# A change to a kernel

A Trainium2 kernel in raw Bass. Each change is traced through the code before it is run; then its result is given, and at the end why.

## The inputs

From the reference program:

~~~python
kernel_name = 'mk_macaron_d1_jaxref_r8_72c62c'
~~~

The reference program's inputs, by name, type and shape:

~~~text
L0_attn_x: float32 [4, 512, 256]
L0_attn_wq_codes: float32 [256, 2048]
L0_attn_wq_scales: float32 [8, 2048]
L0_attn_bq: float32 [2048]
L0_attn_wk_codes: float32 [256, 2048]
L0_attn_wk_scales: float32 [8, 2048]
L0_attn_bk: float32 [2048]
L0_attn_wv_codes: float32 [256, 2048]
L0_attn_wv_scales: float32 [8, 2048]
L0_attn_bv: float32 [2048]
L0_attn_wo_codes: float32 [2048, 256]
L0_attn_wo_scales: float32 [64, 256]
L0_attn_bo: float32 [256]
L0_ffn_router_w: float32 [16, 256]
L0_ffn_gate_w: float32 [16, 256, 128]
L0_ffn_up_w: float32 [16, 256, 128]
L0_ffn_down_w: float32 [16, 128, 256]
L0_ffn_shared_gate_w: float32 [256, 256]
L0_ffn_shared_up_w: float32 [256, 256]
L0_ffn_shared_down_w: float32 [256, 256]
~~~

## The kernel

This version passes the check below. Parts that the changes do not touch are left out, as marked.

~~~python
from contextlib import ExitStack
import concourse.bass as bass
from concourse import mybir
P = 128
F32 = mybir.dt.float32
F32R = mybir.dt.float32r
BF16 = mybir.dt.bfloat16
F16 = mybir.dt.float16
I32 = mybir.dt.int32
U32 = mybir.dt.uint32
ALU = mybir.AluOpType
ACT = mybir.ActivationFunctionType
# ... lines 13 to 16 left out
B, S, D = 4, 512, 256
NTOK = B * S
NT = NTOK // P
KT = D // P
H, HD = 16, 128
QB = S // P
NE, TOPK, FE, FS = 16, 2, 128, 256
HG = 4
NG = H // HG
UNITS = B * H
# ... lines 27 to 32 left out
REGION = NTOK + P
# ... lines 34 to 38 left out
W_SH = KT * 2 * FS + (FS // P) * D
W_EX = KT * 2 * FE + D
# ... lines 41 to 49 left out
PARTS_G = 4 * HG
# ... lines 51 to 66 left out
O_SH = O_XT + 2 * KT * NTOK
# ... lines 68 to 80 left out
        self.t, self.at = tensor, start
# ... lines 82 to 85 left out
class Steps:
    def __init__(self, eng, sem):
        self.eng, self.sem, self.n = eng, sem, 0
    def did(self, ins):
        ins.then_inc(self.sem, 1)
        self.n += 1
    def settle(self):
        self.eng.wait_ge(self.sem, self.n)
    def link(self, ins):
        self.did(ins)
        self.settle()
class Views:
    pass
SEMAPHORES = (
    "cst_in rw_in rw tri b_in bo_in bo bias w_hi w_lo e_in dv av pool_steps "
    "pre_in pre_mul pre_out "
    "rstd0 rstda rstd1 ve0 vea ve1 lnact xn_act0 xn_acta xn_act1 xn_dve0 xn_dvea xn_dve1 xn_pool1 "
    "xt0 xta xt1 xt_hi0 xt_hia xt_hi1 xt_lo0 xt_loa xt_lo1 "
    "lg0 lg1 lg_sb rk_sb l_read0 l_read1 hot0 hot1 e2 rank0 rank1 cnt pos0 pos1 posp "
# ... lines 105 to 108 left out
    "wprep q k v s o y q_hi q_lo k_hi k_lo v_hi v_lo max exp sums rsum p_a p_b cast_pool o_hi o_lo y_add sh_out sh_in"
).split()
def build(nc, t):
    with ExitStack() as ctx:
# ... lines 113 to 121 left out
        R = sb("R", [P, R_WORDS], F32R)
# ... lines 123 to 130 left out
        m.mv = sb("mv", [P, NT, 2])
        m.ln = sb("ln", [P, 2, 4, QB])
        m.rstd = sb("rstd", [P, 2, NT])
        m.rw = sb("rw", [P, KT, 2, NE], F32R)
# ... lines 135 to 153 left out
        m.bank = [ctx.enter_context(nc.psum_tensor(f"bank{i}", [P, 512], F32)) for i in range(8)]
# ... lines 155 to 159 left out
        m.xT = R[:, O_XT:O_SH].rearrange("p (l k n) -> p l k n", l=2, k=KT)
# ... lines 161 to 167 left out
        m.xsT = c.cut(2 * 2 * 2 * KT * P).rearrange("p (b l j n) -> p b l j n", b=2, l=2, j=2)
        m.hrT = c.cut(2 * 2 * 2 * P).rearrange("p (b l n) -> p b l n", b=2, l=2)
        c = Carver(R, O_Z)
        m.Wv = c.cut(2 * 2 * KT * HG * HD).rearrange("p (g l k n) -> p g l k n", g=2, l=2, k=KT)
        m.V = c.cut(2 * 2 * QB * HG * HD).rearrange("p (i l b n) -> p i l b n", i=2, l=2, b=QB)
        m.Wh = c.cut(HG * 3 * 2 * PART).rearrange("p (h a l n) -> p h a l n", h=HG, a=3, l=2)
# ... lines 174 to 183 left out
        m.xna = Yw[:, TOPK * QB * D:2 * TOPK * QB * D].rearrange("p (b t d) -> p b t d", b=2, t=QB)
# ... lines 185 to 190 left out
        m.rwT = Pw[:, 2 * P:2 * P + KT * NE].rearrange("p (k e) -> p k e", k=KT)
# ... lines 192 to 205 left out
        m.lg_sb = c.cut(2 * QB * NE)
        m.rk_sb = c.cut(QB * NE)
# ... lines 208 to 248 left out
def shared_banks(f, step):
    return (6, 0) if f == 0 and step < EARLY[0] else (0, 6)
def shared_place(m, f, k):
    if k < 2 * EARLY[f]:
        return m.sg_first[:, k % 2].rearrange("p (i d) -> p i d", i=2)
    return m.sg_later[:, k % 2]
LANDING = {(0, 0): 0, (0, 2): 2, (0, 3): 3, (1, 0): 0, (1, 1): 1}
def landing(m, f, b, k, i):
    if (f, b) in LANDING:
        q, half = LANDING[f, b], i % 2
        at = q * S + half * D
        return m.xT[:, k, i // 2, at:at + D].bitcast(F32)
    if (f, b) == (1, B - 1):
        return m.yx[:, k, i, :]
    return m.yb[:, 0, k, i, :]
def s_bank(m, qb):
    return m.bank[2 + qb]
def halves(a):
    return a.rearrange("p (i d) -> p i d", i=2)
def batch_of(u):
# ... lines 269 to 275 stand in the diff
END = {2: ("Ta", 1, 1), 3: ("V", 5), 4: ("V", 7), 6: ("Ta", 2, 1), 7: ("V", 9), 8: ("V", 11),
       10: ("Ta", 3, 1), 11: ("V", 13), 12: ("V", 15)}
END.update({t: ("V", t + 3) for t in range(13, 53)})
# ... lines 279 to 285 stand in the diff
CHOSEN = {59: 0, 62: 1}
RSTD = {u + 1: x for u, x in list(STATS.items()) + list(STATS_END.items())}
def weight_work():
    work = {1: [("o", 0, 0)], 2: [("o", 0, 1)], 3: [("o", 0, 2)], 4: [("o", 0, 3)]}
    for g in range(1, NG):
        first = 16 * g
        for hh in range(HG):
            at = 4 + hh // 2 if g == 1 else first - 8 + hh // 2
            work.setdefault(at, []).append(("v", g, hh))
        for hh in range(HG):
            work.setdefault(first - HG + hh, []).extend([("q", g, hh), ("k", g, hh)])
        for hh in range(HG):
            work.setdefault(first + max(0, hh - 1), []).append(("o", g, hh))
    return work
WEIGHTS_AT = weight_work()
FETCH_LAST = {1: (0, 1, 2), 2: (3, 4, 5), 3: (6, 7)}
BIAS_O = {18: (0,), 19: (1, 2), 20: (3,)}
# ... lines 303 to 306 left out
PIECES = 4
def part_of(kind, g, hh):
    return g * PARTS_G + {"v": hh, "q": HG + 2 * hh, "k": HG + 2 * hh + 1, "o": 3 * HG + hh}[kind]
# ... lines 310 to 313 left out
def sync_program(nc, sp, t, m, s):
# ... lines 315 to 323 left out
    sp.dma_start(m.rwT[:], t["router"].rearrange("p (k e) -> p k e", k=KT)).then_inc(s["rw_in"], 16)
# ... lines 325 to 332 left out
    def empty_piece(i):
        e, n = i // PIECES, P // PIECES
        r0, rows = e * REGION + i % PIECES * (REGION // PIECES), REGION // PIECES
        sp.dma_start(m.xs_dram[1][r0:r0 + rows, :].rearrange("(p a) d -> p (a d)", p=n),
# ... lines 337 to 339 left out
    def flip(u, half):
        sp.wait_ge(s["p_a"], QB * u + 2 * half + 2)
        sp.wait_ge(s["p_b"], QB * u + 2 * half + 2)
# ... lines 343 to 397 left out
    for n in range(4, 3 * HG):
# ... lines 399 to 404 left out
    for u in range(UNITS):
# ... lines 406 to 409 left out
        for kind, g, hh in WEIGHTS_AT.get(u + 1, ()):
            part(part_of(kind, g, hh))
        if u == 11:
            sp.wait_ge(s["comb0"], B)
            sp.wait_ge(s["xta"], KT * B)
# ... lines 415 to 429 left out
        if u == 61:
            sp.wait_ge(s["o"], UNITS - 4)
# ... lines 432 to 435 left out
    sp.wait_ge(s["cast_pool"], 8 * (UNITS - 1))
    sp.dma_start(m.sh_words, m.sh_dram).then_inc(s["sh_in"], 16)
    sp.wait_ge(s["k"], UNITS)
    sp.wait_ge(s["q"], UNITS)
    sp.wait_ge(s["y"], UNITS - 3)
    expert(8)
    sp.wait_ge(s["s"], 4 * UNITS)
    expert(12)
    sp.wait_ge(s["y"], UNITS - 2)
    expert(9)
    sp.wait_ge(s["o"], UNITS)
    for e in (13, 14, 15, 5, 6, 7):
        expert(e)
    sp.wait_ge(s["y"], UNITS - 1)
    expert(10)
    sp.wait_ge(s["y"], UNITS)
# ... lines 452 to 462 left out
def pool_program(nc, pool, m, s):
    rows_of = lambda q: m.rows[:, QB * q:QB * q + QB, :]
    def to_experts(f, q, k):
        for i in range(QB):
            n = QB * q + i
            nc.gpsimd.indirect_dma_start(
                out=m.xs_dram[f], out_offset=bass.IndirectOffsetOnAxis(ap=m.pos[:, k, n:n + 1], axis=0),
                in_=rows_of(q)[:, i, :], in_offset=None).then_inc(s["scat0" if q < QB - 1 else "scat_3"], 16)
# ... lines 471 to 487 left out
    for q in range(QB):
# ... lines 489 to 492 left out
        if q == QB - 1:
            pool.wait_ge(s["behind"], 1)
            pool.wait_ge(s["xt_hi0"], KT * QB)
# ... lines 496 to 499 left out
    st = Steps(pool, s["pool_steps"])
    pool.wait_ge(s["b_in"], 16)
    nc.gpsimd.tensor_scalar(m.bias[:, 0, :], m.bias[:, 0, :], SM_SCALE, None, ALU.mult).then_inc(s["bias"], 1)
    nc.gpsimd.tensor_scalar(m.bias[:, 2, :], m.bias[:, 2, :], P_SCALE, None, ALU.mult).then_inc(s["bias"], 1)
    values = [("v", 0, i) for i in range(HG)]
    others = [(a, 0, i) for i in range(HG) for a in "qk"]
    def scaled(kind, g, hh):
# ... lines 507 to 509 left out
        if kind == "q":
            st.link(nc.gpsimd.tensor_scalar(scales, scales, SM_SCALE, None, ALU.mult))
        st.link(nc.gpsimd.tensor_tensor(codes, codes, scales, ALU.mult))
    def halved(kind, g, hh):
        codes = m.raw[:, 0, part_of(kind, g, hh) % 4, :]
        if kind == "v":
            wait(pool, s["v"], 16 * g - 16)
            hi, lo = (m.Wv[:, g % 2, l, :, hh * HD:(hh + 1) * HD] for l in range(2))
            src = codes.rearrange("p (k n) -> p k n", k=KT)
# ... lines 519 to 556 left out
    for j in range(TOPK * QB):
        fetch(0, 1, j)
        if j < HG - 1:
            halved(*values[j + 1])
        else:
            weights(*others[j - HG + 1])
    stored(0, 2)
    pool.wait_ge(s["gu"], 6)
    for j in range(TOPK * QB):
        fetch(0, 2, j)
        if j < HG - 1:
            weights(*others[HG + 1 + j])
    def normalize(q):
        pool.wait_ge(s["rstd1"], q + 1)
        for i in range(QB * q, QB * q + QB):
            nc.gpsimd.tensor_scalar(m.rows[:, i, :], m.X[:, i, :], m.mv[:, i, 0:1], m.rstd[:, 0, i:i + 1],
                                    ALU.subtract, ALU.mult).then_inc(s["xn_pool1"], 1)
        pool.wait_ge(s["xn_pool1"], QB * (q + 1))
    rank = m.rk_sb.rearrange("p (t e) -> p t e", e=NE).unsqueeze(1).broadcast_to([P, TOPK, QB, NE])
    def positions(q):
        g, hot = nc.gpsimd, m.hot[:, q % 2]
        pool.wait_ge(s["rk_sb"], q + 1)
        st.link(g.tensor_tensor(hot, hot, rank, ALU.mult))
        for n in (8, 4, 2, 1):
            st.link(g.tensor_tensor(hot[:, :, :, 0:n], hot[:, :, :, 0:n], hot[:, :, :, n:2 * n], ALU.add))
        g.tensor_copy(m.pos[:, :, QB * q:QB * q + QB], hot[:, :, :, 0]).then_inc(s["posp"], 1)
    def place(q, k, i):
        n = QB * q + i
        nc.gpsimd.indirect_dma_start(
            out=m.xs_dram[1], out_offset=bass.IndirectOffsetOnAxis(ap=m.pos[:, k, n:n + 1], axis=0),
            in_=rows_of(q)[:, i, :], in_offset=None).then_inc(s["scat0" if q < QB - 1 else "scat_3"], 16)
# ... lines 588 to 590 left out
    for t in range(1, UNITS + 1):
# ... lines 592 to 599 left out
        for b in BIAS_O.get(t, ()):
# ... lines 601 to 604 left out
            nc.gpsimd.tensor_tensor(xb, xb, m.bo.unsqueeze(1).broadcast_to([P, QB, D]), ALU.add).then_inc(s["bo"], 1)
# ... lines 606 to 630 left out
    pool.wait_ge(s["y_add"], UNITS // 4)
    place(2, 0, 1)
    pool.wait_ge(s["xt_hi1"], KT * QB)
# ... lines 634 to 664 left out
def act_program(nc, act, t, m, s):
    X, bank = m.X, m.bank
    lnact = [0]
    def rstd(ph, q):
        ln = m.ln[:, q % 2]
        act.wait_ge(s[f"ve{ph}"], q + 1 - (ph == "a"))
        nc.scalar.activation(ln[:, 1, :], ln[:, 0, :], ACT.Ln).then_inc(s["lnact"], 1)
        lnact[0] += 1
        act.wait_ge(s["lnact"], lnact[0])
        nc.scalar.activation(ln[:, 1, :], ln[:, 1, :], ACT.Exp, scale=-0.5).then_inc(s["lnact"], 1)
        lnact[0] += 1
    def normalize(ph, q, dst, tiles):
        act.wait_ge(s[f"rstd{ph}"], q + 1)
        for i in tiles:
            nc.scalar.activation(dst[:, i, :], X[:, QB * q + i, :], ACT.Identity,
                                 bias=m.rstd[:, 1, QB * q + i:QB * q + i + 1],
                                 scale=m.rstd[:, 0, QB * q + i:QB * q + i + 1]).then_inc(s[f"xn_act{ph}"], 1)
    def xt_hi(ph, q, kt, bk):
        act.wait_ge(s[f"xt{ph}"], KT * q + kt + 1)
        if ph == "a" and q in (2, 3):
            act.wait_ge(s["comb0"], q + 1)
        nc.scalar.activation(m.xT[:, 0, kt, q * S:(q + 1) * S], bank[bk][:], ACT.Copy).then_inc(s[f"xt_hi{ph}"], 1)
    rows_of = lambda q: m.rows[:, QB * q:QB * q + QB, :]
    split = iter(range(NCHUNK))
    def split_hi(count):
        for _, c in zip(range(count), split):
            act.wait_ge(m.staged[c % STAGES], 16 * (c // STAGES + 1))
            nc.scalar.activation(chunk_place(m, c)[0], m.stg[c % STAGES], ACT.Copy).then_inc(s["w_hi"], 1)
# ... lines 693 to 696 left out
    def shared_hi(f, k):
        act.wait_ge(s["h"], 2 * QB * f + k + 1)
        wait(act, s["dn"], 2 * QB * f + 2 * (k // 2))
        nc.scalar.activation(halves(m.hT[:, k % 2, 0, :]), shared_place(m, f, k), ACT.Copy).then_inc(s["h_hi"], 1)
    def tiles(f):
        for p in range(-1, NPAIR + 2):
            if p + 1 < NPAIR:
# ... lines 704 to 706 left out
                nc.scalar.activation(m.xsT[:, b, 0].rearrange("p j n -> p (j n)"), bank[b][:], ACT.Copy)\
# ... lines 708 to 714 left out
            if 0 <= p - 1 < NPAIR:
# ... lines 716 to 718 left out
                nc.scalar.activation(m.hrT[:, b, 0, :], bank[4 + b][:, 0:2 * P], ACT.Copy)\
                    .then_inc(s["r_hhi"], 1)
            if 0 <= p - 2:
# ... lines 722 to 724 left out
                nc.scalar.activation(m.dnb[:, b], bank[6 + p % 2][:], ACT.Copy).then_inc(s["r_ev"], 1)
# ... lines 726 to 728 left out
    def xt_his(ph, q, bk):
        for kt in range(KT):
            xt_hi(ph, q, kt, bk + kt)
    nc.scalar.preload_act_table_set("natural_log_exp_and_others")
    rstd(0, 0)
    normalize(0, 0, rows_of(0), (0, 1))
    act.wait_ge(s["rw_in"], 16)
    nc.scalar.activation(m.rw[:, :, 0, :], m.rwT[:], ACT.Copy).then_inc(s["rw"], 1)
    xt_his(0, 0, 0)
    rstd(0, 1)
    for r0 in range(2 * FIRST_RUN * P, NR * P, REGION):
        r1 = min(r0 + REGION, NR * P)
        nc.scalar.dma_start(m.y_tiles[r0:r1, :].rearrange("(p a) d -> p (a d)", p=P),
                            t["empty"][:, 0:(r1 - r0) // P * D]).then_inc(s["blank"], 16)
    normalize(0, 1, rows_of(1), range(QB))
    xt_his(0, 1, 0)
    rstd(0, 2)
    split_hi(3)
    normalize(0, 2, rows_of(2), range(QB))
    xt_his(0, 2, 0)
    rstd(0, 3)
    normalize(0, 3, rows_of(3), range(QB))
# ... lines 751 to 762 left out
    tiles(0)
    xna = lambda b: m.xna[:, b % 2]
# ... lines 765 to 768 left out
    normalize("a", 0, xna(0), (2, 3))
# ... lines 770 to 778 left out
    def v_hi(n, bk=0):
        act.wait_ge(s["v"], n + 1)
        wait(act, s["o"], 4 * (n // 4) - 4)
        nc.scalar.activation(m.V[:, n // 4 % 2, 0, n % 4, :], bank[bk][:], ACT.Copy).then_inc(s["v_hi"], 1)
    def qk_hi(bk, dst, name, u, which):
        h = HG * group_of(u) + u % HG
        act.wait_ge(s[name], u + 1)
        wait(act, s["s"], 4 * u)
        nc.scalar.activation(dst[:, 0, :], bank[bk][:], ACT.Identity, bias=m.bias[:, which, h:h + 1],
                             scale=1.0).then_inc(s[f"{name}_hi"], 1)
    def exp_(u, qb):
        act.wait_ge(s["max"], 4 * u + (qb + 1))
        wait(act, s["rsum"], 2 * (u - 1) + qb // 2 + 1)
        nc.scalar.activation(s_bank(m, qb)[:], s_bank(m, qb)[:], ACT.Exp, bias=m.mx[:, qb:qb + 1], scale=1.0,
                             accum_out=m.sm[:, qb:qb + 1]).then_inc(s["exp"], 1)
    def scaled(u, half):
        done = 4 * u + 2 * half + 2
        pair = slice(2 * half, 2 * half + 2)
        act.wait_ge(s["exp"], done)
        nc.scalar.activation(m.sm[:, pair], m.sm[:, pair], ACT.Copy, scale=1.0 / P_SCALE).then_inc(s["sums"], 1)
    def p_a(u, qb):
        act.wait_ge(s["rsum"], 2 * u + qb // 2 + 1)
        wait(act, m.flipped[qb // 2], 16 * u)
        nc.scalar.activation(m.planes[:, qb, 0, :], s_bank(m, qb)[:], ACT.Copy, scale=m.ri[:, qb:qb + 1])\
            .then_inc(s["p_a"], 1)
    def o_hi(u):
        h = HG * group_of(u) + u % HG
        act.wait_ge(s["o"], u + 1)
# ... lines 807 to 826 stand in the diff
    v_hi(0, 0)
    v_hi(1, 1)
    exp_(0, 0)
    exp_(0, 1)
    scaled(0, 0)
    p_a(0, 0)
    p_a(0, 1)
    exp_(0, 2)
    exp_(0, 3)
    scaled(0, 1)
    qk_hi(1, m.qT, "q", 1, 0)
    p_a(0, 2)
    p_a(0, 3)
# ... lines 840 to 859 stand in the diff
            exp_(u, 2)
            exp_(u, 3)
            scaled(u, 1)
        if u + 1 < UNITS:
            qk_hi(0, m.kT, "k", u + 1, 1)
# ... lines 865 to 877 stand in the diff
    shared(1, 0)
    shared_hi(1, 0)
    shared(1, 1)
    shared_hi(1, 1)
    shared(1, 2)
    choice_weights(1)
    shared(1, 3)
    shared_hi(1, 2)
    shared_hi(1, 3)
    tiles(1)
    for k in range(2 * EARLY[1], 2 * QB):
        shared(1, k)
        shared_hi(1, k)
def dve_program(nc, dve, m, s):
    X, bank = m.X, m.bank
    v_ = nc.vector
    st = Steps(dve, s["dv"])
    te3 = lambda a: a.rearrange("p (t e) -> p t e", e=NE)
    def block_statistics(q, i):
        st.did(v_.bn_stats(m.stats[:, i, :], X[:, QB * q + i, :]))
    def statistics(ph, q):
# ... lines 899 to 901 left out
    def all_blocks(q):
        st.settle()
        for i in range(QB):
            st.did(v_.bn_aggr(m.mv[:, QB * q + i, :], m.stats[:, i, :]))
        st.settle()
    def variance(ph, q):
        v_.tensor_scalar(m.ln[:, q % 2, 0, :], m.mv[:, QB * q:QB * q + QB, 1], LN_EPS, None, ALU.add)\
            .then_inc(s[f"ve{ph}"], 1)
    lnact = [0]
    def rstd(ph, q):
        ve, r0, a, b = (m.ln[:, q % 2, i, :] for i in range(4))
        tiles = slice(QB * q, QB * q + QB)
        lnact[0] += 2
        dve.wait_ge(s["lnact"], lnact[0])
        dve.wait_ge(s[f"ve{ph}"], q + 1 - (ph == "a"))
        st.link(v_.scalar_tensor_tensor(out=a, in0=ve, scalar=-0.5, in1=r0, op0=ALU.mult, op1=ALU.mult))
        st.link(v_.tensor_tensor(b, a, r0, ALU.mult))
# ... lines 919 to 924 stand in the diff
        st.link(v_.tensor_scalar(ve, m.mv[:, tiles, 1], LN_EPS, None, ALU.add))
        st.link(v_.tensor_scalar(a.bitcast(I32), ve.bitcast(I32), 1, None, ALU.logical_shift_right))
        st.link(v_.tensor_scalar(r0.bitcast(I32), a.bitcast(I32), -1.0, ROOT_SEED, ALU.mult, ALU.add))
        for new in (r0, r0, m.rstd[:, 0, tiles]):
            st.link(v_.scalar_tensor_tensor(out=a, in0=ve, scalar=-0.5, in1=r0, op0=ALU.mult, op1=ALU.mult))
            st.link(v_.tensor_tensor(b, a, r0, ALU.mult))
            st.link(v_.scalar_tensor_tensor(out=new, in0=b, scalar=1.5, in1=r0, op0=ALU.add, op1=ALU.mult))
        v_.scalar_tensor_tensor(out=m.rstd[:, 1, tiles], in0=m.mv[:, tiles, 0], scalar=-1.0,
                                in1=m.rstd[:, 0, tiles], op0=ALU.mult, op1=ALU.mult).then_inc(s[f"rstd{ph}"], 1)
    def normalize(ph, q, dst, tiles):
        for i in tiles:
            n = QB * q + i
            v_.tensor_scalar(dst[:, i, :], X[:, n, :], m.mv[:, n, 0:1], m.rstd[:, 0, n:n + 1],
                             ALU.subtract, ALU.mult).then_inc(s[f"xn_dve{ph}"], 1)
    def xt_lo(ph, q, kt, bk):
        dve.wait_ge(s[f"xt_hi{ph}"], KT * q + kt + 1)
        part = m.xT[:, :, kt, q * S:(q + 1) * S]
        v_.tensor_tensor(part[:, 1], bank[bk][:], part[:, 0].bitcast(F32), ALU.subtract)\
            .then_inc(s[f"xt_lo{ph}"], 1)
# ... lines 944 to 953 left out
    def best_two(f, q, L):
        if f == 1 and q < 2:
            dve.wait_ge(s["lg_sb"], q + 1)
# ... lines 957 to 960 left out
        for i in range(QB):
            st.did(v_.max(m.top[:, i, :], m.lg[:, i, :]))
    def marked(f, q):
# ... lines 964 to 966 left out
        st.settle()
        for i in range(QB):
            st.did(v_.max_index(m.idx[:, i, :], m.top[:, i, :], m.lg[:, i, :]))
        st.did(v_.tensor_tensor(m.dl[:, 0, QB * q:QB * q + QB], m.top[:, :, 1], m.top[:, :, 0], ALU.subtract))
        st.settle()
        best = m.idx[:, :, 0:TOPK].rearrange("p t k -> p k t").unsqueeze(3).broadcast_to([P, TOPK, QB, NE])
        st.link(v_.tensor_tensor(hot, iota, best, ALU.is_equal))
        v_.tensor_tensor(m.A[:, 1 + QB * q:1 + QB * q + QB, :], hot[:, 0], hot[:, 1], ALU.add)\
            .then_inc(s[f"hot{f}"], 1)
    def positions(f, q, rank):
        hot = m.hot[:, q % 2]
        dve.wait_ge(s[f"rank{f}"], q + 1)
        st.link(v_.tensor_tensor(hot, hot, rank.unsqueeze(1).broadcast_to([P, TOPK, QB, NE]), ALU.mult))
# ... lines 980 to 985 left out
    def counted(f, cnt):
        dve.wait_ge(s["cnt"], f + 1)
        for q in (2, 3):
            st.did(v_.reduce_sum(count[:, q, :], cnt[:, 0:QB * (q + 1), :].rearrange("p t e -> p e t"), AX_X))
        st.settle()
    def behind():
        st.link(v_.scalar_tensor_tensor(out=m.own, in0=m.iota, scalar=c1[:, C_FILL:C_FILL + 1],
                                        in1=count[:, QB - 1, :], op0=ALU.is_equal, op1=ALU.mult))
        st.link(v_.reduce_sum(m.tt[:, 0:1], m.own, AX_X))
        v_.tensor_scalar(m.fill[:], m.tt[:, 0:1], c1[:, C_FILL + 1:C_FILL + 2], float(D), ALU.add, ALU.mult)\
            .then_inc(s["behind"], 1)
    def shifts():
        at = ahead
        st.link(v_.tensor_tensor(at, cum, length, ALU.subtract))
        st.link(v_.scalar_tensor_tensor(out=at, in0=at, scalar=float(P), in1=m.begin[:, 0:SEG], op0=ALU.mult,
                                        op1=ALU.subtract))
        last = SEG - NE
        st.did(v_.tensor_copy(m.shift[:, 0:1], at[:, 0:1]))
        st.did(v_.tensor_tensor(m.shift[:, 1:NE], at[:, 1:NE], at[:, last:SEG - 1], ALU.subtract))
        st.did(v_.tensor_tensor(m.shift[:, NE:SEG], at[:, NE:SEG], at[:, 0:last], ALU.subtract))
    def needs(f, cnt):
        flat = m.hot[:].rearrange("p a b c d -> p (a b c d)")
        cube = [P, B, RUNS, NE]
        for q in range(2):
            st.did(v_.reduce_sum(count[:, q, :], cnt[:, 0:QB * (q + 1), :].rearrange("p t e -> p e t"), AX_X))
        st.settle()
        st.link(v_.tensor_tensor(count, count, base.unsqueeze(1).broadcast_to([P, B, NE]), ALU.add))
# ... lines 1013 to 1016 left out
        st.link(v_.tensor_tensor(ends, ends, cum.unsqueeze(1).broadcast_to([P, B, SEG]), ALU.mult))
# ... lines 1018 to 1023 left out
        v_.tensor_scalar(m.need[:], stores[0:1, :], 16.0, float(PUT_F * f), ALU.mult, ALU.add).then_inc(s["need"], 1)
    def in_tiles(f, k, q):
        tokens = slice(QB * q, QB * q + QB)
# ... lines 1027 to 1031 left out
        st.settle()
# ... lines 1033 to 1035 left out
        st.link(v_.tensor_tensor(over, over, m.shift[:].unsqueeze(1).broadcast_to([P, QB, SEG]), ALU.mult))
        st.link(v_.reduce_sum(m.skipped, over, AX_X))
        v_.tensor_tensor(m.gpos[:, k, tokens], m.pos[:, k, tokens], m.skipped, ALU.add).then_inc(s["gpos"], 1)
    def tables(f):
        past, off = m.tt[:, 0:1], m.tt[:, 1:2]
        st.did(v_.tensor_copy(m.upto[:, 0], count[:, 2]))
        st.link(v_.tensor_scalar(m.upto[:, 1:3], count[:, 2:4], float(P - 1), None, ALU.add))
        st.link(v_.tensor_scalar(m.upto, m.upto, 7, None, ALU.logical_shift_right))
        st.did(v_.scalar_tensor_tensor(out=by_run(m.begin[:, 0:SEG])[:, 1:RUNS], in0=m.upto[:, 0:RUNS - 1], scalar=float(P),
                                       in1=base.unsqueeze(1).broadcast_to([P, RUNS - 1, NE]), op0=ALU.mult, op1=ALU.add))
        st.did(v_.tensor_copy(length[:, 0:NE], m.upto[:, 0]))
        st.link(v_.tensor_tensor(by_run(length)[:, 1:RUNS], m.upto[:, 1:RUNS], m.upto[:, 0:RUNS - 1], ALU.subtract))
        st.did(v_.tensor_tensor_scan(cum, m.one[:, 0:SEG], length, 0.0, ALU.mult, ALU.add))
        st.link(v_.tensor_tensor(ahead, m.begin[:, 1:SEG + 1], m.begin[:, 0:SEG], ALU.subtract))
        st.link(v_.scalar_tensor_tensor(out=ahead, in0=length, scalar=float(-P), in1=ahead, op0=ALU.mult, op1=ALU.add))
        st.link(v_.tensor_scalar(m.shift, cum, c1[:, C_T:C_T + 1], None, ALU.is_le))
        st.did(v_.reduce_sum(past, m.shift, AX_X))
        st.link(v_.tensor_tensor(ahead, m.shift, ahead, ALU.mult))
        st.link(v_.reduce_sum(m.tt[:, 3:4], ahead, AX_X))
        v_.tensor_scalar(off, m.tt[:, 3:4], c1[:, C_T + 1:C_T + 2], float(SPARE), ALU.add, ALU.min)\
# ... lines 1056 to 1058 left out
        at = TABLE[0]
        v_.tensor_copy(m.toff[:], bank[2][0:1, at:at + NPAIR]).then_inc(s[f"toff{f}"], 1)
        v_.tensor_copy(m.words[:], bank[2][0:1, at + NPAIR:TABLE[1]]).then_inc(s[f"toff{f}"], 1)
    def choice_weights(f):
        e2, a = m.dl[:, 1, :], m.dl[:, 2, :]
        dve.wait_ge(s["e2"], f + 1)
        st.link(v_.tensor_scalar(a, e2, 2.0, 2.0, ALU.mult, ALU.add))
        st.link(v_.reciprocal(m.wt[:, 0, :], a))
        st.link(v_.tensor_tensor(m.wt[:, 1, :], m.wt[:, 0, :], e2, ALU.mult))
# ... lines 1068 to 1070 left out
    def shared_mul(f, k):
        dve.wait_ge(s["silu"], 2 * QB * f + k + 1)
        sg = shared_place(m, f, k)
        v_.tensor_tensor(sg, halves(bank[shared_banks(f, k // 2)[0] + k % 2][:]), sg, ALU.mult).then_inc(s["h"], 1)
# ... lines 1075 to 1079 left out
    def shared_add(f, step):
        for i in range(2):
            dve.wait_ge(s["dn"], 2 * QB * f + 2 * step + i + 1)
            x2 = X[:, QB * step + 2 * i:QB * step + 2 * i + 2, :].rearrange("p t d -> p (t d)")
            v_.scalar_tensor_tensor(out=x2, in0=bank[shared_banks(f, step)[1] + i][:], scalar=0.5, in1=x2, op0=ALU.mult, op1=ALU.add)\
                .then_inc(s["x_add"], 1)
    def tiles(f):
        for p in range(-1, NPAIR + 1):
# ... lines 1088 to 1095 left out
            if 0 <= p < NPAIR:
# ... lines 1097 to 1099 left out
                v_.tensor_tensor(m.hr[:, b], up, m.hr[:, b], ALU.mult).then_inc(s["r_h"], 1)
# ... lines 1101 to 1111 left out
    def combine_block(f, b, k, i):
        if i == 0:
# ... lines 1114 to 1116 left out
            st.settle()
        n = QB * b + i
        ins = v_.scalar_tensor_tensor(out=X[:, n, :], in0=landing(m, f, b, k, i), scalar=m.wt[:, k, n:n + 1],
                                      in1=X[:, n, :], op0=ALU.mult, op1=ALU.add)
        if f == 1 and k == 1 and i % 2 == 1:
            ins.then_inc(s["comb1"], 1)
        elif f == 0 and k == 1 and i == QB - 1:
            ins.then_inc(s["comb0"], 1)
        else:
            st.did(ins)
    def combine_half(f, b, k):
        for i in range(QB):
            combine_block(f, b, k, i)
    def combined(b):
        dve.wait_ge(s["comb0"], b + 1)
        st.settle()
    def xt_los(ph, q, bk):
        for kt in range(KT):
            xt_lo(ph, q, kt, bk + kt)
# ... lines 1136 to 1139 left out
    st.did(v_.memset(m.A[:, 0, :], 0.0))
# ... lines 1141 to 1143 left out
    rstd("0", 0)
# ... lines 1145 to 1152 left out
    rstd("0", 1)
    dve.wait_ge(s["cst_in"], 32)
    st.link(v_.tensor_copy(m.A[0:1, 0, :], m.cst[0:1, C_S:C_S + NE]))
    st.did(v_.tensor_copy(m.tri[:], m.tri_one[:, 0:P]))
    v_.tensor_copy(m.one[:], m.tri_one[:, P:2 * P]).then_inc(s["tri"], 1)
    st.did(v_.tensor_copy(m.begin, c1[:, C_S:C_S + SEG + 1]))
# ... lines 1159 to 1164 left out
    rstd("0", 2)
# ... lines 1166 to 1172 left out
    rstd("0", 3)
# ... lines 1174 to 1195 left out
    tiles(0)
    xna = lambda b: m.xna[:, b % 2]
# ... lines 1198 to 1204 left out
    normalize("a", 0, xna(0), (0, 1))
# ... lines 1206 to 1208 left out
    combine_half(0, 1, 0)
# ... lines 1210 to 1215 left out
    def v_lo(n, bk=0):
        dve.wait_ge(s["v_hi"], n + 1)
        par = n // 4 % 2
        v_.tensor_tensor(m.V[:, par, 1, n % 4, :], bank[bk][:], m.V[:, par, 0, n % 4, :].bitcast(F32), ALU.subtract)\
            .then_inc(s["v_lo"], 1)
    def bias_lo(bk, dst, name, u, which):
        h = HG * group_of(u) + u % HG
        dve.wait_ge(s[f"{name}_hi"], u + 1)
        v_.scalar_tensor_tensor(out=dst[:, 1, :], in0=bank[bk][:], scalar=m.bias[:, which, h:h + 1],
                                in1=dst[:, 0, :].bitcast(F32), op0=ALU.add, op1=ALU.subtract)\
# ... lines 1226 to 1230 left out
    def rsum(u, half):
        done = 4 * u + 2 * half + 2
        pair = slice(2 * half, 2 * half + 2)
        dve.wait_ge(s["sums"], 2 * u + half + 1)
        wait(dve, s["p_a"], done - 4)
        wait(dve, s["p_b"], done - 4)
        v_.reciprocal(m.ri[:, pair], m.sm[:, pair]).then_inc(s["rsum"], 1)
    def p_b(u, qb):
        dve.wait_ge(s["p_a"], 4 * u + (qb + 1))
        wait(dve, m.flipped[qb // 2], 16 * u)
        v_.scalar_tensor_tensor(out=m.planes[:, qb, 1, :], in0=s_bank(m, qb)[:], scalar=m.ri[:, qb:qb + 1],
                                in1=m.planes[:, qb, 0, :], op0=ALU.mult, op1=ALU.subtract).then_inc(s["p_b"], 1)
    def y_add(it):
        b = it % B
        dve.wait_ge(s["y"], 4 * it + 4)
        if B <= it < 2 * B:
            dve.wait_ge(s["bo"], b + 1)
        for i in range(2):
            x2 = X[:, QB * b + 2 * i:QB * b + 2 * i + 2, :].rearrange("p t d -> p (t d)")
            ins = v_.scalar_tensor_tensor(out=x2, in0=bank[6 + i][:], scalar=1.0 / P_SCALE, in1=x2,
                                          op0=ALU.mult, op1=ALU.add)
# ... lines 1252 to 1263 stand in the diff
            if ph == "a":
                combined(q)
            else:
                dve.wait_ge(s["y_add"], 13 + q)
                st.settle()
        block_statistics(q, i)
        if i == QB - 1:
            all_blocks(q)
            variance(ph, q)
    def between(u, point):
        if u in COMBINE:
            combine_block(0, *COMBINE[u], point)
        if u in STATS:
            block_taken(u, point)
        if point == 2 and u in CHOOSE:
            best_two(1, CHOOSE[u], lg4(m.lg_sb))
        if point == 2 and u in CHOSEN:
            marked(1, CHOSEN[u])
    dve.wait_ge(s["bias"], 2)
    bias_lo(2, m.kT, "k", 0, 1)
    bias_lo(3, m.qT, "q", 0, 0)
# ... lines 1285 to 1292 stand in the diff
    shared_add(0, 3)
    p_b(0, 0)
    rsum(0, 1)
    p_b(0, 1)
    bias_lo(1, m.qT, "q", 1, 0)
# ... lines 1298 to 1308 stand in the diff
        if u < UNITS:
# ... lines 1310 to 1338 stand in the diff
            y_add(u // 4 - 1)
        if u in STATS_END:
            ph, q = STATS_END[u]
            dve.wait_ge(s["y_add"], 13 + q)
            st.settle()
            statistics(ph, q)
            variance(ph, q)
        if u == UNITS:
            choose(1, 2, lg4(bank[3][:, 0:2 * QB * NE]))
    positions(1, 2, K0)
    y_add(UNITS // 4 - 1)
    dve.wait_ge(s["y_add"], UNITS // 4)
    st.settle()
    statistics("1", 3)
    variance("1", 3)
    rstd("1", 3)
    dve.wait_ge(s["rstd1"], QB)
# ... lines 1356 to 1372 left out
    tiles(1)
    shared_h(1, 4)
    combine_half(1, 1, 0)
    shared_h(1, 5)
    combine_half(1, 1, 1)
    shared_h(1, 6)
    shared_add(1, 2)
    combine_half(1, 2, 0)
    shared_h(1, 7)
    combine_half(1, 2, 1)
    combine_half(1, 3, 0)
    combine_half(1, 3, 1)
    dve.wait_ge(s["comb1"], 2 * B)
    st.settle()
# ... lines 1387 to 1394 left out
def pe_program(nc, pe, m, s):
    bank, xT, ident = m.bank, m.xT, m.ident
    def transposed(ph, q, kt, bk, src):
        for i in range(QB):
            last = nc.tensor.transpose(bank[bk][:, i * P:(i + 1) * P], src[:, i, kt * P:(kt + 1) * P], ident)
        last.then_inc(s[f"xt{ph}"], 1)
    rows_of = lambda q: m.rows[:, QB * q:QB * q + QB, :]
    xna = lambda b: m.xna[:, b % 2]
    def logits(f, q, out):
        n = 2 * NE
        for kt in range(KT):
            pe.wait_ge(s[f"xt_lo{f}"], KT * q + kt + 1)
            both, hi = m.rw[:, kt].rearrange("p l e -> p (l e)"), m.rw[:, kt, 0, :]
            for i in range(QB):
                tok = slice(q * S + i * P, q * S + (i + 1) * P)
                if kt == 0:
                    nc.tensor.matmul(out[:, i * n:(i + 1) * n], xT[:, 0, kt, tok], both, start=i == 0, stop=False)
                nc.tensor.matmul(out[:, i * n:i * n + NE], xT[:, 1, kt, tok], hi, start=False, stop=False)
                if kt > 0:
                    last = nc.tensor.matmul(out[:, i * n:(i + 1) * n], xT[:, 0, kt, tok], both, start=False,
                                            stop=i == QB - 1)
        last.then_inc(s[f"lg{f}"], 1)
    def ranks(f, q, out):
        pe.wait_ge(s[f"hot{f}"], q + 1)
        flat = m.A[:].rearrange("p t e -> p (t e)")
        at = (1 + QB * q) * NE
        nc.tensor.matmul(out, m.tri[:], flat[:, at:at + 64], start=True, stop=False)
        for back in range(QB * q + QB, 1, -1):
            a = max(0, back - 1 - QB * q) * NE
            nc.tensor.matmul(out[:, a:64], m.one[:], flat[:, at - back * NE + a:at - back * NE + 64],
                             start=False, stop=False)
        nc.tensor.matmul(out, m.one[:], flat[:, at - NE:at - NE + 64], start=False, stop=True)\
            .then_inc(s[f"rank{f}"], 1)
# ... lines 1428 to 1432 left out
        at, row = TABLE[0], m.cst[:, C_ROW:C_ROW + NPAIR + WORDS]
# ... lines 1434 to 1436 left out
    Wg = [m.Wsh[:, l, 0:W_SH - 2 * D].rearrange("p (k g n) -> p k g n", k=KT, g=2) for l in range(2)]
    Wd = [m.Wsh[:, l, W_SH - 2 * D:W_SH].rearrange("p (j n) -> p j n", j=2) for l in range(2)]
    def gate_up(f, k):
        step, j = k // 2, k % 2
        wait(pe, s["h"], 2 * QB * f + k - 1)
        tok = slice(step * S, (step + 1) * S)
        for g, out in ((0, bank[4 + j]), (1, bank[shared_banks(f, step)[0] + j])):
            last = product(nc, out[:], [(Wg[0][:, kt, g, j * P:(j + 1) * P], Wg[1][:, kt, g, j * P:(j + 1) * P],
                                         xT[:, 0, kt, tok], xT[:, 1, kt, tok]) for kt in range(KT)])
        last.then_inc(s["gu"], 1)
    def down(f, step):
        pe.wait_ge(s["h_lo"], 2 * QB * f + step * 2 + 2)
        for i in range(2):
            wait(pe, s["x_add"], 2 * QB * f + 2 * (step - 1) + i + 1)
            for qb in (2 * i, 2 * i + 1):
                tok = slice(qb * P, (qb + 1) * P)
                last = product(nc, bank[shared_banks(f, step)[1] + i][:, (qb % 2) * D:(qb % 2 + 1) * D],
# ... lines 1454 to 1461 left out
    def tiles(f, word):
        def expert(tile):
            return pe.snap((word[tile // 4] >> (6 * (tile % 4))) & (NE - 1), min_val=0, max_val=NE - 1)
        for p in range(-1, NPAIR + 2):
            if p + 1 < NPAIR:
# ... lines 1467 to 1469 left out
                for j in range(2):
                    i = 2 * (p + 1) + j
                    for kt in range(KT):
                        at = (j * KT + kt) * P
                        last = nc.tensor.transpose(bank[b][:, at:at + P], m.rows[:, i % NT, kt * P:(kt + 1) * P], ident)
                last.then_inc(s["r_xt"], 1)
            if 0 <= p < NPAIR:
# ... lines 1477 to 1480 left out
                elif p == 0:
# ... lines 1482 to 1484 left out
                for j in range(2):
                    gu = [[m.We[:, bass.ds(es[j], 1), l, kt * 2 * FE:(kt + 1) * 2 * FE].rearrange("p a n -> p (a n)")
                           for l in range(2)] for kt in range(KT)]
                    last = product(nc, bank[2 + b][:, j * 2 * FE:(j + 1) * 2 * FE],
                                   [(m.xsT[:, b, 0, j, kt * P:(kt + 1) * P], m.xsT[:, b, 1, j, kt * P:(kt + 1) * P],
                                     gu[kt][0], gu[kt][1]) for kt in range(KT)])
# ... lines 1491 to 1498 left out
            if 0 <= p - 2:
# ... lines 1500 to 1505 left out
                for j in range(2):
                    dw = [m.We[:, bass.ds(es[j], 1), l, KT * 2 * FE:W_EX].rearrange("p a n -> p (a n)")
# ... lines 1508 to 1515 left out
    def first(q):
        pe.wait_ge(s["xn_act0"], QB * (q + 1) - 2)
        pe.wait_ge(s["xn_dve0"], 2)
        for kt in range(KT):
            wait(pe, s["xt_lo0"], KT * (q - 1) + kt + 1)
            transposed("0", q, kt, kt, rows_of(q))
    def first_logits(q):
        wait(pe, s["l_read0"], q)
        logits(0, q, L0)
    def first_ranks(q):
        wait(pe, s["pos0"], q)
        ranks(0, q, K0)
# ... lines 1528 to 1550 left out
    tiles(0, word)
# ... lines 1552 to 1560 left out
    for kt in range(KT):
        transposed("a", 0, kt, 2 + kt, xna(0))
    down(0, 2)
    gate_up(0, 7)
    def proj(u, which, bk, name):
        b, hh = batch_of(u), u % HG
        w_ = m.Wh[:, hh, which].rearrange("p l (k n) -> p l k n", k=KT)
        tok = slice(b * S, (b + 1) * S)
        product(nc, bank[bk][:], [(w_[:, 0, kt, :], w_[:, 1, kt, :], xT[:, 0, kt, tok], xT[:, 1, kt, tok])
                                  for kt in range(KT)]).then_inc(s[name], 1)
    def v_block(n, bk=0):
        it, jb = n // 4, n % 4
        pe.wait_ge(s["wprep"], (it // B) * PARTS_G + HG)
        pe.wait_ge(s["xt_loa"], KT * (it % B) + KT)
        tok = slice((it % B) * S + jb * P, (it % B) * S + (jb + 1) * P)
        par = (it // B) % 2
        product(nc, bank[bk][:], [(xT[:, 0, kt, tok], xT[:, 1, kt, tok], m.Wv[:, par, 0, kt, :], m.Wv[:, par, 1, kt, :])
                                  for kt in range(KT)]).then_inc(s["v"], 1)
    def scores(u, qb):
        wait(pe, s["p_b"], 4 * (u - 1) + qb + 1)
        q = slice(qb * P, (qb + 1) * P)
        product(nc, s_bank(m, qb)[:], [(m.qT[:, 0, q], m.qT[:, 1, q], m.kT[:, 0, :], m.kT[:, 1, :])])\
            .then_inc(s["s"], 1)
    def pv(u, kb):
        pe.wait_ge(s["cast_pool"], 8 * u + 2 * kb + 2)
        hh, par = u % HG, (u // HG) % 2
        vh, vl = (m.V[:, par, l, kb, hh * HD:(hh + 1) * HD] for l in range(2))
        ph, pl = m.PT[:, 0, kb, :], m.PT[:, 1, kb, :]
        nc.tensor.matmul(bank[1][:], vh, ph, start=(kb == 0), stop=False)
        nc.tensor.matmul(bank[1][:], vh, pl, start=False, stop=False)
        ins = nc.tensor.matmul(bank[1][:], vl, ph, start=False, stop=(kb == QB - 1))
        if kb == QB - 1:
            ins.then_inc(s["o"], 1)
    def out_proj(u):
        hh = u % HG
        pe.wait_ge(s["wprep"], part_of("o", group_of(u), hh) + 1)
        pe.wait_ge(s["o_lo"], u + 1)
        if hh == 0:
            wait(pe, s["y_add"], u // 4)
        wh, wl = (m.Wh[:, hh, 2, l, :] for l in range(2))
        for qb in range(QB):
            out = bank[6 + qb // 2][:, (qb % 2) * D:(qb % 2 + 1) * D]
            oh, ol = (m.oT[:, l, qb * P:(qb + 1) * P] for l in range(2))
            nc.tensor.matmul(out, oh, wh, start=(hh == 0 and qb % 2 == 0), stop=False)
# ... lines 1605 to 1626 stand in the diff
            pe.wait_ge(s["k_lo"], at[0] + 1)
        elif kind == "V":
            pe.wait_ge(s["v_lo"], at[0] + 1)
        elif kind in ("Ta", "T1"):
            pe.wait_ge(s["xt_lo" + kind[1]], KT * at[0] + at[1] + 1)
        elif kind == "L1":
            pe.wait_ge(s["lg_sb"], at[0] + 1)
        else:
            pe.wait_ge(s["rk_sb"], at[0] + 1)
    def prepared(u):
        pe.wait_ge(s["wprep"], part_of("k", group_of(u), u % HG) + 1)
    prepared(0)
    pe.wait_ge(s["xt_loa"], KT)
    proj(0, 1, 2, "k")
    proj(0, 0, 3, "q")
    pe.wait_ge(s["h"], 2 * QB)
    v_block(0, 0)
    v_block(1, 1)
    down(0, 3)
    pe.wait_ge(s["k_lo"], 1)
    pe.wait_ge(s["q_lo"], 1)
    for qb in range(QB):
        scores(0, qb)
    prepared(1)
    pe.wait_ge(s["v_lo"], 2)
    proj(1, 0, 1, "q")
    proj(1, 1, 0, "k")
# ... lines 1654 to 1673 stand in the diff
            proj(u + 1, 0, 1, "q")
            read(held[0])
            proj(u + 1, 1, 0, "k")
# ... lines 1677 to 1682 stand in the diff
        if u + 1 < UNITS:
            pe.wait_ge(s["q_lo"], u + 2)
        if u <= UNITS:
            pe.wait_ge(s["v_lo"], 4 * ((u - 1) // 4) + 4)
            for kb in range(QB):
                pv(u - 1, kb)
        if u in END:
            in_bank_0(END[u])
    pe.wait_ge(s["l_read1"], 3)
    ranks(1, 2, K0)
    out_proj(UNITS - 1)
    pe.wait_ge(s["sh_in"], 16)
    gate_up(1, 0)
    gate_up(1, 1)
    pe.wait_ge(s["xn_act1"], 2)
    pe.wait_ge(s["xn_dve1"], 2)
    transposed("1", 3, 0, 2, rows_of(3))
    pe.wait_ge(s["pos1"], 1)
    transposed("1", 3, 1, 3, rows_of(3))
    logits(1, 3, L0)
    gate_up(1, 2)
    gate_up(1, 3)
    ranks(1, 3, K0)
    pe.wait_ge(s["l_read1"], QB)
    counts(1, CNT)
    pe.wait_ge(s["y_add"], UNITS // 4)
# ... lines 1709 to 1712 left out
    tiles(1, word)
# ... lines 1714 to 1735 left out
def kernel(**inputs):
# ... lines 1737 to 1749 left out
    def part(kind, h):
# ... lines 1751 to 1753 left out
        return (rows(cd[:, h * HD:(h + 1) * HD]).reshape(P, -1),
                sc[:, h * HD:(h + 1) * HD].reshape(KT, 4, HD).transpose(1, 0, 2).reshape(4, -1))
    parts = []
    for g in range(NG):
        parts += [part("v", HG * g + i) for i in range(HG)]
        parts += [part(k, HG * g + i) for i in range(HG) for k in "qk"]
        parts += [part("o", HG * g + i) for i in range(HG)]
    arrays = {
# ... lines 1762 to 1768 left out
        "attn_bias": np.concatenate([w[k].reshape(H, HD).T for k in ("bq", "bk", "bv")], -1),
# ... lines 1770 to 1779 left out
~~~

## The check

Each version is built for the chip and then run in the instruction-level simulator with its race detector on. The run must end, and the outputs must be finite and agree with the reference within bounds. A version can fail by a data race, a semaphore race, a deadlock, NaN or inf, wrong values, a read of memory that it has not written, or a refusal by the build. The simulator fills memory that was never written with NaN and refuses most reads of bytes that still belong to an earlier tile.

## Change 1, to the kernel above

~~~diff
--- before.py
+++ after.py
@@ -269,7 +269,7 @@
     return (u // HG) % B
 def group_of(u):
     return u // (HG * B)
-MIDDLE = {2: ("Ta", 1, 0), 3: ("V", 4), 4: ("V", 6), 6: ("Ta", 2, 0), 7: ("V", 8), 8: ("V", 10),
+LATE = {2: ("Ta", 1, 0), 3: ("V", 4), 4: ("V", 6), 6: ("Ta", 2, 0), 7: ("V", 8), 8: ("V", 10),
           10: ("Ta", 3, 0), 11: ("V", 12), 12: ("V", 14),
           53: ("V", 56), 54: ("V", 58), 56: ("T1", 0, 1), 57: ("V", 60), 58: ("V", 62), 60: ("R1", 0),
           61: ("L1", 1), 63: ("R1", 1)}
@@ -279,7 +279,7 @@
 END.update({53: ("V", 57), 54: ("V", 59), 55: ("T1", 0, 0), 56: ("L1", 0), 57: ("V", 61), 58: ("V", 63),
             59: ("T1", 1, 0), 60: ("T1", 1, 1), 62: ("T1", 2, 0), 63: ("T1", 2, 1)})
 PERIODS = UNITS + 2
-COMBINE = {1: (2, 0), 2: (2, 1), 5: (3, 0), 6: (3, 1)}
+COMBINE = {2: (2, 0), 3: (2, 1), 6: (3, 0), 7: (3, 1)}
 STATS = {0: ("a", 1), 4: ("a", 2), 8: ("a", 3), 54: ("1", 0), 58: ("1", 1)}
 STATS_END = {61: ("1", 2)}
 CHOOSE = {57: 0, 61: 1}
@@ -807,20 +807,20 @@
         wait(act, s["y"], u)
         nc.scalar.activation(m.oT[:, 0, :], bank[1][:], ACT.Identity, bias=m.bias[:, 2, h:h + 1],
                              scale=1.0).then_inc(s["o_hi"], 1)
-    def extra(event):
+    def extra(event, bk):
         kind, *at = event
         if kind == "V":
-            v_hi(*at)
+            v_hi(*at, bk)
         elif kind in ("Ta", "T1"):
-            xt_hi(kind[1], *at, 0)
+            xt_hi(kind[1], *at, bk)
         elif kind == "L1":
             act.wait_ge(s["lg1"], at[0] + 1)
             wait(act, s["l_read1"], at[0])
-            nc.scalar.activation(m.lg_sb, bank[0][:, 0:2 * QB * NE], ACT.Copy).then_inc(s["lg_sb"], 1)
+            nc.scalar.activation(m.lg_sb, bank[bk][:, 0:2 * QB * NE], ACT.Copy).then_inc(s["lg_sb"], 1)
         else:
             act.wait_ge(s["rank1"], at[0] + 1)
             wait(act, s["posp"], at[0])
-            nc.scalar.activation(m.rk_sb, bank[0][:, 0:QB * NE], ACT.Copy).then_inc(s["rk_sb"], 1)
+            nc.scalar.activation(m.rk_sb, bank[bk][:, 0:QB * NE], ACT.Copy).then_inc(s["rk_sb"], 1)
     act.wait_ge(s["bias"], 2)
     qk_hi(2, m.kT, "k", 0, 1)
     qk_hi(3, m.qT, "q", 0, 0)
@@ -840,20 +840,20 @@
     qk_hi(0, m.kT, "k", 1, 1)
     v_hi(2, 6)
     v_hi(3, 7)
-    rstd(*STATS[0])
     for u in range(1, PERIODS):
         if u >= 2:
             o_hi(u - 2)
         if u - 1 in END:
-            extra(END[u - 1])
+            extra(END[u - 1], 0)
         if u < UNITS:
             exp_(u, 0)
             exp_(u, 1)
             scaled(u, 0)
+        if u in RSTD:
+            rstd(*RSTD[u])
+        if u < UNITS:
             p_a(u, 0)
             p_a(u, 1)
-        if u in MIDDLE:
-            extra(MIDDLE[u])
         if u + 1 < UNITS:
             qk_hi(1, m.qT, "q", u + 1, 0)
         if u < UNITS:
@@ -865,13 +865,11 @@
         if u < UNITS:
             p_a(u, 2)
             p_a(u, 3)
+        if u in LATE:
+            extra(LATE[u], 2)
         if u in RSTD and RSTD[u][0] == "a":
             b = RSTD[u][1]
             normalize("a", b, xna(b), range(QB))
-        if u in STATS:
-            rstd(*STATS[u])
-        if u in STATS_END:
-            rstd(*STATS_END[u])
     rstd("1", 3)
     normalize("1", 3, rows_of(3), (2, 3))
     xt_his("1", 3, 2)
@@ -919,6 +917,26 @@
         st.link(v_.scalar_tensor_tensor(out=m.rstd[:, 0, tiles], in0=b, scalar=1.5, in1=r0, op0=ALU.add, op1=ALU.mult))
         v_.scalar_tensor_tensor(out=m.rstd[:, 1, tiles], in0=m.mv[:, tiles, 0], scalar=-1.0,
                                 in1=m.rstd[:, 0, tiles], op0=ALU.mult, op1=ALU.mult).then_inc(s[f"rstd{ph}"], 1)
+    def rstd_step(u, step):
+        if u not in RSTD:
+            return
+        ph, q = RSTD[u]
+        ve, r0, a, b = (m.ln[:, q % 2, i, :] for i in range(4))
+        tiles = slice(QB * q, QB * q + QB)
+        if step == 0:
+            lnact[0] += 2
+            dve.wait_ge(s["lnact"], lnact[0])
+            st.did(v_.scalar_tensor_tensor(out=a, in0=ve, scalar=-0.5, in1=r0, op0=ALU.mult, op1=ALU.mult))
+        elif step == 1:
+            st.settle()
+            st.did(v_.tensor_tensor(b, a, r0, ALU.mult))
+        elif step == 2:
+            st.settle()
+            st.did(v_.scalar_tensor_tensor(out=m.rstd[:, 0, tiles], in0=b, scalar=1.5, in1=r0, op0=ALU.add, op1=ALU.mult))
+        else:
+            st.settle()
+            v_.scalar_tensor_tensor(out=m.rstd[:, 1, tiles], in0=m.mv[:, tiles, 0], scalar=-1.0,
+                                    in1=m.rstd[:, 0, tiles], op0=ALU.mult, op1=ALU.mult).then_inc(s[f"rstd{ph}"], 1)
     def root(ph, q):
         ve, r0, a, b = (m.ln[:, q % 2, i, :] for i in range(4))
         tiles = slice(QB * q, QB * q + QB)
@@ -1252,12 +1270,12 @@
             if i == 0:
                 st.did(ins)
         ins.then_inc(s["y_add"], 1)
-    def extra(event):
+    def extra(event, bk):
         kind, *at = event
         if kind == "V":
-            v_lo(*at)
+            v_lo(*at, bk)
         elif kind in ("Ta", "T1"):
-            xt_lo(kind[1], *at, 0)
+            xt_lo(kind[1], *at, bk)
     def block_taken(u, i):
         ph, q = STATS[u]
         if i == 0:
@@ -1285,8 +1303,11 @@
     shared_add(0, 2)
     v_lo(0, 0)
     v_lo(1, 1)
+    combine_half(0, 1, 1)
     max_(0, 0)
     max_(0, 1)
+    block_taken(0, 0)
+    block_taken(0, 1)
     rsum(0, 0)
     max_(0, 2)
     max_(0, 3)
@@ -1298,11 +1319,10 @@
     p_b(0, 2)
     p_b(0, 3)
     bias_lo(0, m.kT, "k", 1, 1)
-    combine_half(0, 1, 1)
     v_lo(2, 6)
     v_lo(3, 7)
-    for i in range(QB):
-        block_taken(0, i)
+    block_taken(0, 2)
+    block_taken(0, 3)
     for u in range(1, PERIODS):
         if u >= 2:
             bias_lo(1, m.oT, "o", u - 2, 2)
@@ -1310,29 +1330,30 @@
             max_(u, 0)
             max_(u, 1)
         if u - 1 in END:
-            extra(END[u - 1])
+            extra(END[u - 1], 0)
         if u < UNITS:
             rsum(u, 0)
-        if u in RSTD:
-            rstd(*RSTD[u])
-        if u < UNITS:
             max_(u, 2)
             max_(u, 3)
             p_b(u, 0)
-        if u in MIDDLE:
-            extra(MIDDLE[u])
+        rstd_step(u, 0)
         if u + 1 < UNITS:
             bias_lo(1, m.qT, "q", u + 1, 0)
+        rstd_step(u, 1)
         if u < UNITS:
             p_b(u, 1)
             rsum(u, 1)
+        rstd_step(u, 2)
         if u + 1 < UNITS:
             bias_lo(0, m.kT, "k", u + 1, 1)
+        rstd_step(u, 3)
         if u < UNITS:
             between(u, 0)
             p_b(u, 2)
             between(u, 1)
             p_b(u, 3)
+            if u in LATE:
+                extra(LATE[u], 2)
             between(u, 2)
             between(u, 3)
         if 5 <= u < UNITS and u % 4 == 1:
@@ -1605,22 +1626,22 @@
             nc.tensor.matmul(out, oh, wl, start=False, stop=False)
             ins = nc.tensor.matmul(out, ol, wh, start=False, stop=(hh == HG - 1 and qb % 2 == 1))
         ins.then_inc(s["y"], 1)
-    def extra(event):
+    def extra(event, bk):
         kind, *at = event
         if kind == "V":
-            v_block(*at)
+            v_block(*at, bk)
         elif kind == "Ta":
             b, kt = at
             pe.wait_ge(s["xn_acta"], 2 + QB * b)
-            transposed("a", b, kt, 0, xna(b))
+            transposed("a", b, kt, bk, xna(b))
         elif kind == "T1":
             q, kt = at
             pe.wait_ge(s["xn_pool1"], QB * (q + 1))
-            transposed("1", q, kt, 0, rows_of(q))
+            transposed("1", q, kt, bk, rows_of(q))
         elif kind == "L1":
-            logits(1, at[0], bank[0][:, 0:2 * QB * NE])
+            logits(1, at[0], bank[bk][:, 0:2 * QB * NE])
         else:
-            ranks(1, at[0], bank[0][:, 0:QB * NE])
+            ranks(1, at[0], bank[bk][:, 0:QB * NE])
     def read(event):
         kind, *at = event
         if kind == "K":
@@ -1654,20 +1675,19 @@
     pe.wait_ge(s["x_add"], 2 * QB)
     v_block(2, 6)
     v_block(3, 7)
-    pe.wait_ge(s["v_lo"], HG)
     held = [("K", 1)]
     def in_bank_0(event):
         read(held[0])
-        extra(event)
+        extra(event, 0)
         held[0] = event
     for u in range(1, PERIODS):
+        if u - 1 in LATE:
+            read(LATE[u - 1])
         if u < UNITS:
             pe.wait_ge(s["k_lo"], u + 1)
             pe.wait_ge(s["q_lo"], u + 1)
             for qb in range(QB):
                 scores(u, qb)
-        if u in MIDDLE:
-            in_bank_0(MIDDLE[u])
         if u + 1 < UNITS:
             prepared(u + 1)
             wait(pe, s["o_lo"], u - 1)
@@ -1677,6 +1697,9 @@
             held[0] = ("K", u + 1)
         if 2 <= u <= UNITS:
             out_proj(u - 2)
+        if u in LATE:
+            pe.wait_ge(s["p_b"], 4 * u + 1)
+            extra(LATE[u], 2)
         if u == UNITS:
             pe.wait_ge(s["p_b"], 4 * UNITS)
             logits(1, 2, bank[3][:, 0:2 * QB * NE])
~~~

### Trace

1. Inventory of the diff, in order.
- `MIDDLE` is renamed `LATE`, with the same entries.
- `COMBINE` keys move from 1, 2, 5, 6 to 2, 3, 6, 7.
- ACT `extra` takes a bank. The END events stay in bank 0 and the LATE events use bank 2, after `p_a(u, 3)`.
- ACT `rstd` moves to the `RSTD` period, before `p_a(u, 0)`.
- DVE gains `rstd_step`, four steps on `m.ln` and `m.rstd`.
- DVE `extra` takes a bank.
- DVE prologue: `combine_half(0, 1, 1)` and `block_taken(0, 0..1)` move up.
- DVE loop: `extra(LATE[u], 2)` runs after `p_b(u, 3)`.
- PE `extra` takes a bank.
- PE prologue: the wait `v_lo >= HG` is removed.
- PE loop: `in_bank_0(MIDDLE[u])`, which stood before `proj(u + 1)`, is removed. `read(LATE[u - 1])` is added before `scores`. The LATE event is issued after `out_proj`, behind `p_b >= 4u + 1`.

2. Is bank 2 free when the LATE event writes it? `s_bank(m, 0)` is bank 2. At u=2 the PE waits for `p_b >= 9`, which is `p_b(2, 0)`. That instruction waited for `p_a >= 9`, so the reads of scores (2, 0) on ACT and DVE are over. The next writer is `scores(3, 0)`, behind `read(("Ta", 1, 0))`, which is `xt_loa >= 3`. `xt_lo` itself waits for `xt_hia >= 3`. At u=61 (`L1`) the reader is the ACT copy, and `read` waits for `lg_sb`. At u=63 the read in period 64 waits for `rk_sb >= 2`. Bank 2 closes on both sides.

3. Do the counters stay in order? Within a period the PE issues LATE before END: (Ta,1,0) then (Ta,1,1), V4 then V5, V6 then V7, and V56 then V57. ACT and DVE take LATE late in period u and END early in period u+1. The orders agree on all three queues, so `xta`, `v` and `xt1` mean the same events as before.

4. Does the new PE wait on `p_b` form a cycle? `p_b(u, 0)` needs `p_a(u, 0)`, `rsum(u, 0)`, the scores of u, and `flipped >= 16u`, which is the flips of unit u-1. On the printed lines none of these needs `pv(u - 1)`, which now stands behind the wait. The flip body beyond its `p_a` and `p_b` waits is left out. At u=56, END `L1` needs `xt_lo1 >= 2`. DVE supplies it after `p_b(56, 3)`, and the scores and projections that the DVE work ahead of it needs are already issued. At u=61, `best_two(1, 1)` needs `lg_sb >= 2`, which comes from ACT LATE[61], fed by logits issued after `out_proj(59)`. No cycle shows.

5. `rstd_step`: is the dropped `ve` wait covered? ACT waits for `ve` before its Ln, and step 0 waits for `lnact`, so the order is carried through ACT. Steps 1, 2 and 3 each begin with `st.settle()`, and steps 0 to 2 each count with `st.did`. The intervening `bias_lo`, `p_b` and `rsum` touch no part of `m.ln`. `RSTD` is {1, 5, 9, 55, 59, 62}, one period after each statistic, so `variance` precedes it.

6. COMBINE: batch 2 finishes at u=3, before STATS[4]. Batch 3 finishes at u=7, before STATS[8]. `xt_hi` for q=2, 3 keeps its `comb0` wait. In the prologue, `block_taken(0, 0)` waits for `comb0 >= 2`, which the moved `combine_half(0, 1, 1)` gives just before it. The wait inside `combine_block` for the fetched rows is left out.

7. The removed `v_lo >= HG` protected banks 6 and 7 and V. `pv(0)` at u=1 waits for `v_lo >= 4*(0//4)+4 = 4`, before `out_proj(0)` at u=2 writes banks 6 and 7. That removal is covered.

8. Which waits left with `in_bank_0(MIDDLE[u])`? In period 3 it ran `read(END[2])`, giving `xt_loa >= 2*1+1+1 = 4`, and then `v_block(4)`, which also waits `xt_loa >= KT*1+KT = 4`. Both stood before `proj(4, 0, 1, "q")`. `batch_of(4) = 1`, so this projection reads `xT[:, 0/1, kt, 512:1024]` for kt 0 and 1. Does anything still order it after the writes for (1, 1)?

9. PE period 3 now, line by line:
- `read(LATE[2])`: `xt_loa >= 3`, covering kt=0 only.
- `k_lo >= 4` and `q_lo >= 4`: both are signalled in DVE period 2.
- `scores(3, qb)` wait for `p_b` 9 to 12, of period 2.
- `prepared(4)`: `wprep >= part_of("k", 0, 0) + 1 = 6`, weights only.
- `wait(pe, s["o_lo"], 2)`.
- `proj(4, 0, 1, "q")`. `proj` itself contains no wait, and `product` is handed only `nc` and operands.
- Only then `read(held[0])`, which is `xt_loa >= 4`, followed by the k projection.

The hunk and the printed lines are contiguous here, so no hidden line sits between.

10. Could `o_lo >= 2` carry the order? DVE period 3 runs `bias_lo(1, m.oT, "o", 1, 2)`, which raises `o_lo` to 2, then `max_(3, 0)` and `max_(3, 1)`, and only after them `extra(END[2], 0)`, the `xt_lo("a", 1, 1, 0)` that writes `xT[:, 1, 1, 512:1024]`. On ACT, `o_hi(1)` precedes `extra(END[2], 0)`, the `xt_hi` that writes `xT[:, 0, 1, 512:1024]`. Both writes follow the signals that the PE waits for. The `max_` calls need the scores of unit 3, which the PE issues directly before the projection. So nothing orders the PE read of the kt=1 planes with the DVE write, nor with the ACT write. The Trainium skill says engines synchronize only through semaphores.

11. Other batch changes: in period 7, `proj(8)` reads batch 2 after `xt_loa >= 5` only, while END[6] needs 6. Period 11 repeats it with `proj(12)`, 7 against 8. In later groups all of xT is long complete.

12. Weighing: bank 2, the counter orders, the split rstd and the removed `v_lo` wait hold on the printed lines, and no deadlock is found. The fault met first is in period 3: the q projection of unit 4 reads `xT` (l=0 and 1, kt=1, tokens 512 to 1023) with no semaphore behind the writes of END[2]. It is unordered on every schedule, and the stale data would be finite. The race detector should report it before values are compared. The forecast is a data race.

Verdict before the run: it fails with a data race (chance of passing: 4 in 100).

### Result

The version failed with a data race.

~~~text
RaceCondition: Single-core race (core 0)
READ(R) without proper synchronization with prior op WRITE(R) which is Activation instruction #221, but this READ is only synchronized with Activation instructions through #220.
Prior Instruction I-4984 : ACT Activation wait:S[xta]>=4 out=[dt.float32r@R_set+2560:[[38912, 128], [1, 512]]] in=[dt.float32@bank0_set:[[512, 128], [1, 512]], 0, 1, 0] func=ActivationFunctionType.Copy  update:S[xt_hia]++1
Current Instruction I-15244 :  PE Matmult out=[dt.float32@bank1_set:[[512, 128], [1, 512]]] in=[dt.float32r@R_set+2560:[[38912, 128], [1, 512]], dt.float32r@R_set+23680:[[38912, 128], [1, 128]]] start_tensor_calc=False stop_tensor_calc=False tile_size=(128, 128) tile_position=(0, 0) 
~~~

## Trying a fix

Steps 8 to 11 found this fault. ACT #221, which waits for `xta` >= 4 and reads bank 0, is the `xt_hi` of `END[2]`; PE I-15244 is the bank 1 q projection of `proj(4, 0, 1, "q")`. The repair needs both `xT` planes complete before any unit's projections; `prepared` covers batches 1, 2 and 3 together.

~~~diff
--- before.py
+++ after.py
@@ -1657,4 +1657,5 @@
     def prepared(u):
         pe.wait_ge(s["wprep"], part_of("k", group_of(u), u % HG) + 1)
+        pe.wait_ge(s["xt_loa"], KT * batch_of(u) + KT)
     prepared(0)
     pe.wait_ge(s["xt_loa"], KT)
~~~

`prepared(4)`, `prepared(8)` and `prepared(12)` now wait for `xt_loa` of 4, 6 and 8. Each `xt_lo` waits for its `xt_hi`, so the one wait orders both planes. The new risk is a deadlock, but DVE reaches `extra(END[u - 1], 0)` after two `max_` calls whose scores the PE has already issued, and the transposes came a period earlier. What remains is a second fault in left-out lines, such as the fetch or pool waits around the moved combines. A pass is likely. Chance of passing: 83 in 100.

The patched version passed the check.

The pass confirms that the wait in `prepared` orders the q projections of units 4, 8 and 12 behind both `xT` planes, without deadlock; the patched version was not run on a chip. It cures the fault and keeps the whole change. Given up is the overlap of those three projections with the last `xt_hi` and `xt_lo` of their batch. For unit 0 the wait asks for the count that the next line asks for, and for the other units it asks for a count already awaited earlier in the PE stream.

## Why change 1 failed

The rule that decides is that a read on one engine needs a semaphore wait, direct or through a chain of waits, behind the other engine's write; it comes from the code and from the Trainium skill's overview, where engines synchronize only through semaphores. Before the change, `in_bank_0(MIDDLE[u])` protected the first projection of batches 1 to 3, since it stood ahead of it. A chip would have the same waits and no more, so it could read stale activations; no run on a chip tested whether its timing exposes this.

The trace in hindsight. The forecast was right. Steps 8 to 10 decided it: the waits that left with `in_bank_0`, then 3 against 4 on `xt_loa`, then `o_lo` excluded. Step 11's further cases recount as 5 against 6 for unit 8 and 7 against 8 for unit 12; the patched version mends both. Steps 4 and 6 rested partly on left-out lines, the flip body and the fetched-rows wait. The patched version keeps the bank 2 placement, the split rstd and the removed `v_lo` wait, so the check accepts them together, though no run tested one alone. The failing run had passed only their first uses: the split rstd of period 1, the `pv(0)` that takes over the `v_lo` wait, and the bank 2 event of period 2.

To carry over. When a block that waits and issues work is moved later in one engine's stream, list each semaphore value it waited for and check that every read and write now ahead of it that relied on such a wait still gets its order from another one, including operands the block's own work did not name, such as the next batch's first projection.
